# A change to a kernel

A Trainium2 kernel in raw Bass. Each change is traced through the code before it is run; then its result is given, and at the end why.

## The inputs

From the reference program:

~~~python
kernel_name = 'mk_seq_preln_d1_jaxref_r8_2a67a3'
~~~

The reference program's inputs, by name, type and shape:

~~~text
L0_attn_x: float32 [1, 2048, 128]
L0_attn_Wq: float32 [128, 128]
L0_attn_bq: float32 [128]
L0_attn_Wk: float32 [128, 128]
L0_attn_bk: float32 [128]
L0_attn_Wv: float32 [128, 128]
L0_attn_bv: float32 [128]
L0_attn_Wo: float32 [128, 128]
L0_attn_bo: float32 [128]
L0_attn_decay_params: float32 [16, 2]
L0_attn_mix_weights: float32 [16, 2]
L0_ffn_Wr: float32 [128, 8]
L0_ffn_br: float32 [8]
L0_ffn_W1: float32 [8, 128, 512]
L0_ffn_b1: float32 [8, 512]
L0_ffn_W2: float32 [8, 512, 128]
L0_ffn_b2: float32 [8, 128]
~~~

## The kernel

This version passes the check below. Parts that the changes do not touch are left out, as marked.

~~~python
from contextlib import ExitStack
import numpy as np
import concourse.bass as bass
from concourse import mybir
ALU = mybir.AluOpType
ACT = mybir.ActivationFunctionType
AX = mybir.AxisListType
F32 = mybir.dt.float32
BF16 = mybir.dt.bfloat16
F16 = mybir.dt.float16
P = 128
S = 2048
E = 128
H, D, N = 16, 8, 2
T = S // P
QB = 512
NB = S // QB
BT = QB // P
X, F = 8, 512
FC = F // P
EPS = 1e-5
TOP_P = 0.8
WIDTHS = (1024, 512, 256, 128)
LV = len(WIDTHS)
V = LV + 1
ROWS = N * D
PAIRS = ((0, 0), (0, 1), (1, 0), (1, 1), (0, 2), (2, 0))
KR = len(PAIRS) * ROWS
SH = KR + 3
ASLOTS, BSLOTS, PSLOTS = 3, 3, 6
U = 3
STEPS_IN_LOOP = 12
GROUP = 4
LAG = 3
EARLY = 2
AHEAD = 20
UNITS = T * NB
MAXIMA_SUMS = 2
def block_pieces(own, other, tile):
    if own != other:
        v = 0 if own // 2 != other // 2 else 1
        return [(v, 0, QB)]
    a = tile % BT
    return [(2, 256 * (1 - a // 2), 256), (3, 128 * (a ^ 1), 128), (V - 1, 128 * a, 128)]
def key_order(block):
    diag = [BT * block + a for a in range(BT)]
    rest = [j for j in range(T) if j // BT != block]
    out = []
    for a in range(BT):
        out += rest[3 * a:3 * a + 2] + [diag[a]] + rest[3 * a + 2:3 * a + 3]
    return out
def diagonals(n):
    return sum(key_order(u // T)[u % T] // BT == u // T for u in range(n))
def build_program(nc, a, out):
    ctx = ExitStack()
    with ctx:
        def sb(name, shape, dt=F32):
            return ctx.enter_context(nc.sbuf_tensor(name, shape, dt))
        def sem(name):
            return ctx.enter_context(nc.semaphore(name))
# ... lines 61 to 63 left out
        identb = sb("identb", [P, P], BF16)
# ... lines 65 to 80 left out
        rstd = sb("rstd", [P, T])
        wst = sb("wst", [P, 2 * ROWS])
        base = sb("base", [P, QB])
        xs = sb("xs", [P, V, QB])
        parts = sb("parts", [P, 3, V, QB], BF16)
        stage = [sb(f"stage{s}", [P, 2, V, S], BF16) for s in range(U)]
        masks = sb("masks", [P, U, P])
        maske = sb("maske", [P, 2, P])
        vals = sb("vals", [P, T, H, D])
        vh = sb("vh", [P, U, T, 32])
        probs = sb("probs", [P, PSLOTS, QB])
        pvs = sb("pvs", [P, 2, QB])
        mx = sb("mx", [P, T * NB])
        nm = sb("nm", [P, 2, T])
        nmp = sb("nmp", [P, 3, T], BF16)
        nmT = sb("nmT", [3 * T, P], BF16)
        ou = sb("ou", [P, T, D + 1])
        rz = sb("rz", [P, T])
        SA = [ctx.enter_context(nc.psum_tensor(f"SA{i}", [P, QB], F32)) for i in range(ASLOTS)]
        SB = [ctx.enter_context(nc.psum_tensor(f"SB{i}", [P, QB], F32)) for i in range(BSLOTS)]
        PV = ctx.enter_context(nc.psum_tensor("PV", [P, QB], F32))
        MISC = ctx.enter_context(nc.psum_tensor("MISC", [P, QB], F32))
        in_x = [sem(f"in_x{i}") for i in range(NB)]
        in_c = sem("in_c")
        in_rest = sem("in_rest")
# ... lines 106 to 122 left out
        maske_ready = sem("maske_ready")
        xs_ready = sem("xs_ready")
        high_ready = sem("high_ready")
        pool_chain = sem("pool_chain")
        parts_ready = sem("parts_ready")
        mask_ready = sem("mask_ready")
        staged = [sem(f"staged{s}") for s in range(U)]
        shifted = [sem(f"shifted{s}") for s in range(U)]
        a_made = sem("a_made")
        a_free = sem("a_free")
# ... lines 133 to 158 left out
        class Turn:
            def __init__(self, eng, index, value):
                self.eng, self.index, self.value = eng, index, value
        def count(it, per_head, n):
            if it is None:
                return n
            it.eng.reg_add(it.value, it.index * (U * per_head), n)
            return it.value
        def apart(eng):
            eng.sem_inc(passed, 1)
        def head(it, k):
            return k if it is None else it.index * U + k
        def gathered(it, k):
            return count(it, 16 * 2 * len(PAIRS) * NB // U, (k // U + 1) * (16 * 2 * len(PAIRS) * NB))
        def shifts(it, k):
            return count(it, 16 * 3 * V // U, (k // U + 1) * (16 * 3 * V))
        def turns(eng, body):
            value = eng.alloc_register("wait_value")
            with eng.Fori(0, STEPS_IN_LOOP // U) as index:
                body(Turn(eng, index, value), range(U))
            body(None, range(STEPS_IN_LOOP, H))
        def builds(it, k):
            return it is not None or k + U < H
        def timeline(it, heads):
            units = [(k, n) for k in heads for n in range(UNITS)]
            seq = []
            for u in range(len(units) + LAG + 3):
                if u < len(units):
# ... lines 187 to 190 left out
                    if ahead:
                        seq.append(("a", k, n))
                    if n == UNITS - AHEAD + 3 and (it is not None or k + 1 < H):
                        seq.append(("maxima", k, 0))
                    if n == 10 and builds(it, k):
                        seq.append(("base", k, 0))
                if u >= LAG and u - LAG < len(units) and (u - LAG) % GROUP == GROUP - 1:
                    k, n = units[u - LAG]
                    seq.append(("pv", k, n // GROUP))
# ... lines 200 to 202 left out
                if w >= 0 and w < len(units) and w % T == T - 1:
                    k, n = units[w]
                    seq.append(("sum", k, n // T))
            return seq
        def widen(ap, n):
            return ap.unsqueeze(2).broadcast_to([P, T, n])
        f0 = stage[0][:, :, :, :].rearrange("p a v s -> p (a v s)").bitcast(F32)
        f1 = stage[1][:, :, :, :].rearrange("p a v s -> p (a v s)").bitcast(F32)
        f2 = stage[2][:, :, :, :].rearrange("p a v s -> p (a v s)").bitcast(F32)
        FW = X * F
        x = f2[:, 0:T * E].rearrange("p (t e) -> p t e", e=E)
        x1 = vals[:].rearrange("p t h d -> p t (h d)")
        w1 = f1[:, 0:FW].rearrange("p (x f) -> p x f", x=X)
        w2 = f1[:, FW:2 * FW].rearrange("p (x c h) -> p x c h", x=X, c=FC)
        gates = [(f0, f2)[i // 2][:, (i % 2) * X * QB:(i % 2 + 1) * X * QB].rearrange("p (x q) -> p x q", x=X)
# ... lines 218 to 241 left out
        def _(sp):
# ... lines 243 to 245 left out
            for dst, name in ((ident, "c_ident"), (groups, "c_groups"), (cols, "c_cols"), (dec, "dec"), (mixw, "mix"), (bqk, "bqk"),
                              (wqk, "wqk"), (wv, "wv"), (bvo, "bvo"), (absd, "c_absd"), (dist, "c_dist"),
                              (wo, "wo")):
                src = a[name]
                sp.dma_start(dst[:], src).then_inc(in_c, 16)
            for s in range(U):
                sp.dma_start(stage[s][KR:P, 1, :, :], a["c_rest"]).then_inc(in_rest, 16)
            for s in range(U):
                if s == U - 1:
                    sp.wait_ge(normed, T)
                sp.dma_start(stage[s][SH:P, 0, :, :], a["c_rest"][SH - KR:]).then_inc(in_rest, 16)
            def gather(it, k):
                s = k % U
                sp.wait_ge(parts_ready, count(it, 2, 2 * (k + 1)))
                for side in range(2):
                    for c, pair in enumerate(PAIRS):
                        for i in range(NB):
                            p0 = 2 * ROWS * i + ROWS * side
                            sp.dma_start(stage[s][ROWS * c:ROWS * (c + 1), side, :, QB * i:QB * (i + 1)],
                                         parts[p0:p0 + ROWS, pair[side], :, :]).then_inc(staged[s], 16)
            def maxima_rows(it, k):
                s = k % U
                sp.wait_ge(nmT_ready, count(it, 1, k + 1))
                apart(sp)
                for part in range(3):
                    for v in range(V):
                        sp.dma_start(
                            stage[s][KR + part:KR + part + 1, 0, v, :].rearrange("o (t q) -> o t q", q=P),
                            nmT[T * part:T * (part + 1), :]).then_inc(shifted[s], 16)
            for h in range(U):
                gather(None, h)
            maxima_rows(None, 0)
            def turn(it, heads):
                for k in heads:
                    if it is not None or k + 1 < H:
                        maxima_rows(it, k + 1)
                    sp.wait_ge(exp_done, count(it, UNITS, UNITS * (k + 1) + BSLOTS))
                    apart(sp)
                    if builds(it, k):
                        gather(it, k + U)
            turns(sp, turn)
            sp.wait_ge(mask_ready, 2 * H)
            sp.dma_start(x1, a["x"].rearrange("(t p) e -> p t e", p=P)).then_inc(x1_in, 16)
            sp.dma_start(w1, a["w1"]).then_inc(w1_in, 16)
            sp.dma_start(w2, a["w2"]).then_inc(w2_in, 16)
            sp.dma_start(b1v, a["b1"]).then_inc(w1_in, 16)
            sp.dma_start(wrv, a["wr"]).then_inc(w1_in, 16)
            sp.dma_start(brv, a["br"]).then_inc(w1_in, 16)
            sp.dma_start(b2v, a["b2"]).then_inc(w1_in, 16)
            sp.dma_start(tiev, a["c_tie"]).then_inc(w1_in, 16)
            sp.wait_ge(gT_ready, 4)
            sp.dma_start(a["scratch"], gateT[0:X, :]).then_inc(g_out, 16)
            sp.wait_ge(g_out, 16)
            for i in range(NB):
                sp.dma_start(gates[i], a["scratch"][:, QB * i:QB * (i + 1)].unsqueeze(0)
                             .broadcast_to([P, X, QB])).then_inc(g_in, 16)
            for i in range(NB):
                sp.wait_ge(y_done, i + 1)
                sp.dma_start(out[QB * i:QB * (i + 1), :].rearrange("(t p) e -> p t e", p=P),
                             x1[:, BT * i:BT * (i + 1), :]).then_inc(stored, 16)
            sp.wait_ge(stored, 16 * NB)
        @block.gpsimd
        def _(pool):
# ... lines 309 to 315 left out
            def build(it, k):
                hd = head(it, k)
                done = [0]
                def link(ins):
                    done[0] += 1
                    ins.then_inc(pool_chain, 1)
                    pool.wait_ge(pool_chain, count(it, 8, 8 * k + done[0]))
                if it is not None or k >= 1:
                    pool.wait_ge(base_made, count(it, 1, k))
                apart(pool)
                pool.tensor_copy(wst[:], wqk[:, bass.ds(hd, 1), :]).then_inc(wst_ready, 1)
                pool.wait_ge(base_ready, count(it, 1, k + 1))
                link(pool.tensor_copy(mixh[:], mixt[:, bass.ds(hd, 1), :]))
                if it is not None or k >= 1:
                    pool.wait_ge(parts_ready, count(it, 2, 2 * k))
                apart(pool)
                pool.tensor_scalar(xs[:, V - 1, :], base[:], cols[:, 2:3], None, ALU.mult).then_inc(xs_ready, 1)
                link(pool.tensor_scalar(base[:], base[:], mixh[:, 0:1], None, ALU.mult))
                for v in range(LV):
                    pool.wait_ge(fac_ready, count(it, LV, LV * k + v + 1))
                    pool.tensor_tensor(xs[:, v, :], xs[:, v, :], base[:], ALU.mult).then_inc(xs_ready, 1)
                pool.wait_ge(high_ready, count(it, V, V * (k + 1)))
                halves = (slice(0, 2), slice(2, V))
                for vs in halves:
                    link(pool.tensor_tensor(xs[:, vs], xs[:, vs], parts[:, 0, vs], ALU.subtract))
                for vs in halves:
                    apart(pool)
                    link(pool.tensor_copy(parts[:, 1, vs], xs[:, vs]))
                for vs in halves:
                    pool.tensor_tensor(parts[:, 2, vs], xs[:, vs], parts[:, 1, vs], ALU.subtract)\
                        .then_inc(parts_ready, 1)
                pool.wait_ge(maske_ready, count(it, 1, k + 1))
                for n in range(N):
                    apart(pool)
                    link(pool.tensor_scalar(maske[:, n, :], maske[:, n, :], mixh[:, n + 1:n + 2], None, ALU.mult))
                if it is not None or k >= U:
                    pool.wait_ge(pv_used, count(it, UNITS, UNITS * (k - U + 1) + PSLOTS))
                pool.tensor_tensor(masks[:, k % U, :], maske[:, 0, :], maske[:, 1, :], ALU.add).then_inc(mask_ready, 1)
                pool.tensor_copy(vh[:, k % U, :, 0:D], x1[:, :, bass.ds(hd * D, D)]).then_inc(mask_ready, 1)
            for h in range(U):
                build(None, h)
            def output(it, k):
                hd = head(it, k)
                pool.wait_ge(rz_ready, count(it, 1, k + 1))
                pool.tensor_tensor(
                    xn[:, :, bass.ds(hd * D, D)], ou[:, :, 0:D],
                    widen(rz[:], D), ALU.mult).then_inc(o_ready, 1)
            def turn(it, heads):
                for k in heads:
                    if builds(it, k):
                        build(it, k + U)
                    output(it, k)
            turns(pool, turn)
        @block.scalar
        def _(act):
# ... lines 371 to 378 left out
            for g in range(NB):
                act.wait_ge(transposed, g + 1)
                act.activation(xT[:, QB * g:QB * (g + 1)], (MISC, PV)[g % 2][:, :], ACT.Copy).then_inc(xT_ready, 1)
            act.wait_ge(tables, 1)
            def build(it, k):
                hd = head(it, k)
                act.wait_ge(base_made, count(it, 1, k + 1))
                if it is not None or k >= 1:
                    act.wait_ge(xs_ready, count(it, V, V * k))
                act.activation(base[:], MISC[:, :], ACT.Identity, bias=bqk[:, bass.ds(hd, 1)],
                               scale=cols[:, 0:1]).then_inc(base_ready, 1)
            def factor(it, k, v):
                if v == 0 and (it is not None or k >= 1):
                    act.wait_ge(parts_ready, count(it, 2, 2 * k))
                act.activation(xs[:, v, :], dist[:, QB * v:QB * (v + 1)], ACT.Exp,
                               scale=dec[:, bass.ds(head(it, k), 1)]).then_inc(fac_ready, 1)
            def high(it, k, v):
                order = (V - 1,) + tuple(range(LV))
                act.wait_ge(xs_ready, count(it, V, V * k + v + 1))
                if v == 0 and (it is not None or k >= 1):
                    act.wait_ge(staged[(k - 1) % U], gathered(it, k - 1))
                act.activation(parts[:, 0, order[v], :], xs[:, order[v], :], ACT.Copy).then_inc(high_ready, 1)
            def powers(it, k):
                if it is not None or k >= 1:
                    act.wait_ge(mask_ready, count(it, 2, 2 * k))
                act.activation(maske[:, 0, :], absd[:], ACT.Exp, scale=dec[:, bass.ds(head(it, k) * 2 + H, 1)])
                act.activation(maske[:, 1, :], absd[:], ACT.Exp,
                               scale=dec[:, bass.ds(head(it, k) * 2 + (H + 1), 1)]).then_inc(maske_ready, 1)
            for h in range(U):
                build(None, h)
                for v in range(LV):
                    factor(None, h, v)
                for v in range(V):
                    high(None, h, v)
                powers(None, h)
            def turn(it, heads):
                units = [(k, n) for k in heads for n in range(UNITS)]
                plain = diag = 0
                for u, (k, n) in enumerate(units):
                    i, r = divmod(n, T)
                    if n == 0:
                        plain, diag = (UNITS - T) * k, T * k
                    if key_order(i)[r] // BT == i:
                        diag += 1
                        act.wait_ge(b_diag, count(it, T, diag))
                    else:
                        plain += 1
                        act.wait_ge(b_plain, count(it, UNITS - T, plain))
                    if r == LAG - 1 and u > T:
                        evacuate(it, *((k, i - 1) if i else (k - 1, NB - 1)))
                    act.wait_ge(pv_used, count(it, UNITS, k * UNITS + n + 1))
                    act.activation(probs[:, (k * UNITS + n) % PSLOTS, :], SB[(k * UNITS + n) % BSLOTS][:, :],
                                   ACT.Exp).then_inc(exp_done, 1)
                    if builds(it, k):
                        if n == 13:
                            build(it, k + U)
                        if n in (15, 21, 23, 25):
                            factor(it, k + U, (15, 21, 23, 25).index(n))
                        if n in (29, 31, 37, 41, 45):
                            high(it, k + U, (29, 31, 37, 41, 45).index(n))
                        if n == 57:
                            powers(it, k + U)
                evacuate(it, heads[-1], NB - 1)
            def evacuate(it, k, i):
                act.wait_ge(pv_used, count(it, UNITS, k * UNITS + T * (i + 1) + PSLOTS))
                act.wait_ge(pvs_free, count(it, NB, k * NB + i + 1))
                act.activation(pvs[:, i % 2, :], PV[:, :], ACT.Copy).then_inc(pv_out, 1)
            turns(act, turn)
            for g in range(NB):
                act.wait_ge(oT_made, g + 1)
                act.activation(xT[:, QB * g:QB * (g + 1)], SA[g % 2][:, :], ACT.Copy).then_inc(oT_ready, 1)
            act.wait_ge(bn_done, 4 * T)
            act.activation(rstd[:], mv[:, :, 1], ACT.Sqrt, bias=cols[:, 4:5]).then_inc(sqrt_done, 1)
            for g in range(NB):
                act.wait_ge(transposed, NB + g + 1)
                act.activation(xT[:, QB * g:QB * (g + 1)], SA[g % 2][:, :], ACT.Copy).then_inc(xT_ready, 1)
            act.wait_ge(rt_step, 2)
            act.activation(lg[:], lg[:], ACT.Exp).then_inc(rt_act, 1)
            for g in range(NB):
                act.wait_ge(gT_made, g + 1)
                act.activation(gateT[0:X, QB * g:QB * (g + 1)], SB[g % 2][0:X, :], ACT.Copy).then_inc(gT_ready, 1)
            for i in range(NB):
                for u in range(X * FC):
# ... lines 462 to 466 left out
                act.wait_ge(h_free, X * FC * (i + 1))
                act.activation(yT[:, i, :], (PV, MISC)[i % 2][:, :], ACT.Copy).then_inc(y_out, 1)
        @block.tensor
        def _(pe):
# ... lines 471 to 473 left out
            for g in range(NB):
# ... lines 475 to 477 left out
                for t in range(BT):
                    mm = pe.transpose((MISC, PV)[g % 2][:, P * t:P * (t + 1)], xn[:, BT * g + t, :], ident[:])
                mm.then_inc(transposed, 1)
            for g in range(NB):
                pe.wait_ge(xT_ready, g + 1)
                for t in range(BT):
                    c = BT * g + t
                    mm = pe.matmul((SA[0], SA[1], SA[2], SB[0])[g][:, P * t:P * (t + 1)], xT[:, P * c:P * (c + 1)],
                                   wv[:], start=True, stop=True, skip_group_check=True)
                mm.then_inc(v_made, 1)
            def base_product(it, k):
                pe.wait_ge(wst_ready, count(it, 1, k + 1))
                for i in range(NB):
                    mm = pe.matmul(MISC[32 * i:32 * (i + 1), :], wst[:], xT[:, QB * i:QB * (i + 1)],
                                   start=True, stop=True, skip_group_check=True)
                mm.then_inc(base_made, 1)
            pe.wait_ge(xT_ready, NB)
            for h in range(U):
                if h:
                    pe.wait_ge(base_ready, h)
                base_product(None, h)
            def a_unit(it, k, n):
                i, b = divmod(n, NB)
                s = k % U
                g = (k * UNITS + n)
                pe.wait_ge(a_free, count(it, UNITS, g + 1))
                bank = SA[g % ASLOTS]
                for v, c0, cn in block_pieces(i // BT, b, i):
                    mm = pe.matmul(bank[:, c0:c0 + cn], stage[s][0:KR, 0, v, P * i:P * (i + 1)],
                                   stage[s][0:KR, 1, v, QB * b + c0:QB * b + c0 + cn],
                                   start=True, stop=True, skip_group_check=True)
                mm.then_inc(a_made, 1)
            def maxima(it, k):
                pe.wait_ge(nm_step, count(it, 5, 5 * (k + 1)))
                apart(pe)
                pe.transpose(MISC[:, :].bitcast(BF16)[0:3 * T, 0:P], nmp[:].rearrange("p a t -> p (a t)"), identb[:])\
                  .then_inc(nmT_made, 1)
            pe.wait_ge(in_rest, 16 * 2 * U)
            pe.wait_ge(staged[0], gathered(None, 0))
            for n in range(UNITS):
                a_unit(None, 0, n)
            pe.wait_ge(base_ready, U)
            maxima(None, 0)
            pe.wait_ge(staged[1], gathered(None, 1))
            for n in range(AHEAD):
                a_unit(None, 1, n)
            def turn(it, heads):
                for what, k, n in timeline(it, heads):
                    i, r = divmod(n, T)
                    s = k % U
                    if what == "b":
                        if n == 0:
                            pe.wait_ge(shifted[s], shifts(it, k))
                        j = key_order(i)[r]
                        g = k * UNITS + n
                        pe.wait_ge(exp_done, count(it, UNITS, g + 1))
                        bank = SB[g % BSLOTS]
                        for v, c0, cn in block_pieces(j // BT, i, j):
                            rows = KR if v == V - 1 else P
                            mm = pe.matmul(bank[:, c0:c0 + cn], stage[s][0:rows, 1, v, P * j:P * (j + 1)],
                                           stage[s][0:rows, 0, v, QB * i + c0:QB * i + c0 + cn],
                                           start=True, stop=True, skip_group_check=True)
                        mm.then_inc(b_raw if j // BT == i else b_plain, 1)
                    elif what == "shift":
                        j = key_order(i)[r]
                        if j // BT != i:
                            continue
                        pe.wait_ge(b_masked, count(it, T, k * T + diagonals(n) + 1))
                        c0 = P * (j % BT)
                        pe.matmul(SB[(k * UNITS + n) % BSLOTS][:, c0:c0 + P], stage[s][KR:SH, 1, 0, 0:P],
                                  stage[s][KR:SH, 0, 0, P * j:P * (j + 1)], start=False, stop=True,
                                  skip_group_check=True).then_inc(b_diag, 1)
                    elif what == "a":
                        m = n + AHEAD
                        if m == UNITS:
                            pe.wait_ge(staged[(k + 2) % U], gathered(it, k + 2))
                        a_unit(it, k + 1 + m // UNITS, m % UNITS)
                    elif what == "maxima":
# ... lines 556 to 561 left out
                    elif what == "pv":
# ... lines 563 to 565 left out
                        if r == 0:
                            pe.wait_ge(pv_out, count(it, NB, k * NB + i + 1))
                        pe.wait_ge(exp_done, count(it, UNITS, k * UNITS + GROUP * (n + 1) + BSLOTS))
                        for c in range(GROUP):
                            pe.matmul(PV[32 * c:32 * (c + 1), :], vh[:, s, key_order(i)[r + c], :],
# ... lines 571 to 573 left out
                    elif what == "sum":
# ... lines 575 to 581 left out
                        for t in range(BT):
                            mm = pe.matmul(MISC[:, (D + 1) * t:(D + 1) * (t + 1)], pvs[:, i % 2, P * t:P * (t + 1)],
                                           groups[:], start=True, stop=True, skip_group_check=True)
                        mm.then_inc(pvs_free, 1)
            turns(pe, turn)
            pe.wait_ge(o_ready, H + 1)
            for g in range(NB):
                if g >= 2:
                    pe.wait_ge(oT_ready, g - 1)
                for t in range(BT):
                    mm = pe.transpose(SA[g % 2][:, P * t:P * (t + 1)], xn[:, BT * g + t, :], ident[:])
                mm.then_inc(oT_made, 1)
            for g in range(NB):
                pe.wait_ge(oT_ready, g + 1)
                if g >= 2:
                    pe.wait_ge(x1_ready, g)
                for t in range(BT):
                    c = BT * g + t
                    mm = pe.matmul(SB[g % 2][:, P * t:P * (t + 1)], xT[:, P * c:P * (c + 1)], wo[:],
                                   start=True, stop=True, skip_group_check=True)
                mm.then_inc(wo_made, 1)
            for g in range(NB):
                pe.wait_ge(normed, T + BT * (g + 1))
                if g >= 2:
                    pe.wait_ge(xT_ready, NB + g - 1)
                for t in range(BT):
                    mm = pe.transpose(SA[g % 2][:, P * t:P * (t + 1)], xn[:, BT * g + t, :], ident[:])
                mm.then_inc(transposed, 1)
            pe.wait_ge(xT_ready, 2 * NB)
            pe.wait_ge(w1_in, 16 * 6)
            for t in range(T):
                mm = pe.matmul(SA[2][:, X * t:X * (t + 1)], xT[:, P * t:P * (t + 1)], wrv,
                               start=True, stop=True, skip_group_check=True)
            mm.then_inc(rt_made, 1)
            pe.wait_ge(rt_step, RT_STEPS)
            for g in range(NB):
                if g >= 2:
                    pe.wait_ge(gT_ready, g - 1)
                for t in range(BT):
                    mm = pe.transpose(SB[g % 2][0:X, P * t:P * (t + 1)], gate[:, BT * g + t, :], ident[:])
                mm.then_inc(gT_made, 1)
            pe.wait_ge(w2_in, 16)
            total = NB * X * FC
            def up_product(g):
                i, u = divmod(g, X * FC)
                e, c = divmod(u, FC)
                if g >= 3:
                    pe.wait_ge(up_scaled, g - 2)
                pe.matmul(SA[g % 3][:, :], w1[:, e, P * c:P * (c + 1)], xT[:, QB * i:QB * (i + 1)],
                          start=True, stop=True, skip_group_check=True).then_inc(up_made, 1)
            def down_product(g):
                i, u = divmod(g, X * FC)
# ... lines 634 to 642 left out
                mm = pe.matmul(bank[:, :], w2[:, e, c, :], hT[g % 4], start=False, stop=(u == X * FC - 1),
                               skip_group_check=True)
                mm.then_inc(h_free, 1)
            def y_transposes(i):
                pe.wait_ge(y_out, i + 1)
                if i >= 2:
                    pe.wait_ge(y_done, i - 1)
                for t in range(BT):
                    mm = pe.transpose(SB[i % 2][:, P * t:P * (t + 1)], yT[:, i, P * t:P * (t + 1)], ident[:])
                mm.then_inc(yT_made, 1)
            for g in range(total + 2):
                if g < total:
# ... lines 655 to 661 left out
        def _(dve):
            dve.sem_inc(a_free, ASLOTS)
            dve.sem_inc(ou_step, 1)
            def step_of(s, count, ins):
                count[0] += 1
                ins.then_inc(s, 1)
                dve.wait_ge(s, count[0])
# ... lines 669 to 685 left out
            dve.sem_inc(tables, 1)
            def layer_norm(src, part):
                for t in range(T):
                    if part == 0:
                        dve.wait_ge(in_x[t // BT], 16)
                    dve.bn_stats(stats[:, t, :], src[:, t, :]).then_inc(bn_done, 1)
                dve.wait_ge(bn_done, 2 * T * part + T)
                for t in range(T):
                    dve.bn_aggr(mv[:, t, :], stats[:, t, :]).then_inc(bn_done, 1)
                dve.wait_ge(sqrt_done, part + 1)
                dve.reciprocal(rstd[:], rstd[:]).then_inc(rstd_ready, 1)
                dve.wait_ge(rstd_ready, part + 1)
                for t in range(T):
                    dve.tensor_scalar(xn[:, t, :], src[:, t, :], mv[:, t, 0:1], rstd[:, t:t + 1],
                                      ALU.subtract, ALU.mult).then_inc(normed, 1)
            layer_norm(x, 0)
            for g in range(NB):
# ... lines 703 to 708 left out
            def a_mask(it, k, n):
                i, b = divmod(n, NB)
                if b != i // BT:
                    return
                g = k * UNITS + n
                dve.wait_ge(a_made, count(it, UNITS, g + 1))
                if n == 0:
                    dve.wait_ge(mask_ready, count(it, 2, 2 * (k + 1)))
                tile = SA[g % ASLOTS][:, P * (i % BT):P * (i % BT + 1)]
                dve.tensor_tensor(tile, tile, masks[:, k % U, :], ALU.mult).then_inc(a_masked, 1)
            def a_max(it, k, n):
                i, b = divmod(n, NB)
                g = k * UNITS + n
                if b == i // BT:
                    dve.wait_ge(a_masked, count(it, T, k * T + i + 1))
                else:
                    dve.wait_ge(a_made, count(it, UNITS, g + 1))
                dve.tensor_reduce(mx[:, n:n + 1], SA[g % ASLOTS][:, :], AX.X, ALU.max).then_inc(a_free, 1)
            def finish(it, k):
                c = [0]
                def link(ins):
                    c[0] += 1
                    ins.then_inc(nm_step, 1)
                    dve.wait_ge(nm_step, count(it, 5, 5 * k + c[0]))
                dve.wait_ge(a_free, count(it, UNITS, (k + 1) * UNITS + ASLOTS))
                link(dve.tensor_reduce(nm[:, 0, :], mx[:].rearrange("p (t b) -> p t b", b=NB), AX.X, ALU.max,
                                       negate=True))
                link(dve.tensor_copy(nmp[:, 0, :], nm[:, 0, :]))
                link(dve.tensor_tensor(nm[:, 1, :], nm[:, 0, :], nmp[:, 0, :], ALU.subtract))
                link(dve.tensor_copy(nmp[:, 1, :], nm[:, 1, :]))
                link(dve.tensor_tensor(nmp[:, 2, :], nm[:, 1, :], nmp[:, 1, :], ALU.subtract))
            def maxima_out(it, k):
                dve.wait_ge(nmT_made, count(it, 1, k + 1))
                if it is not None or k >= 1:
                    dve.wait_ge(shifted[(k - 1) % U], shifts(it, k - 1))
                dve.tensor_copy(nmT[:], MISC[:, :].bitcast(BF16)[0:3 * T, 0:P]).then_inc(nmT_ready, 1)
            def first_maxima():
                a_mask(None, 0, 0)
# ... lines 747 to 758 left out
            def mask(it, k, n):
                i, r = divmod(n, T)
                j = key_order(i)[r]
                if j // BT != i:
                    return
                c0 = P * (j % BT)
                tile = SB[(k * UNITS + n) % BSLOTS][:, c0:c0 + P]
                dve.wait_ge(b_raw, count(it, T, k * T + diagonals(n) + 1))
                dve.tensor_tensor(tile, tile, masks[:, k % U, :], ALU.mult).then_inc(b_masked, 1)
            def turn(it, heads):
                units = [(k, n) for k in heads for n in range(UNITS)]
                order = timeline(it, heads)
                ahead = [(k + 1 + (n + AHEAD) // UNITS, (n + AHEAD) % UNITS) for what, k, n in order if what == "a"]
                for u in range(EARLY):
                    mask(it, *units[u])
                a_mask(it, *ahead[0])
                for what, k, n in order:
                    if what == "b":
                        u = (k - heads[0]) * UNITS + n + EARLY
                        if u < len(units):
                            mask(it, *units[u])
                    elif what == "a":
                        m = n + AHEAD
                        u = (k - heads[0]) * UNITS + n + 1
                        if u < len(ahead):
                            a_mask(it, *ahead[u])
                        a_max(it, k + 1 + m // UNITS, m % UNITS)
                        if m == UNITS - 1:
                            finish(it, k + 1)
                    elif what == "maxima":
                        maxima_out(it, k + 1)
                    elif what == "sum":
                        i = n
                        dve.wait_ge(pvs_free, count(it, NB, k * NB + i + 3))
                        if i == 0:
                            dve.wait_ge(o_ready, count(it, 1, k + 1))
                        dve.tensor_copy(ou[:, BT * i:BT * (i + 1), :],
                                        MISC[:, 0:BT * (D + 1)].rearrange("p (t d) -> p t d", t=BT))\
                            .then_inc(ou_step, 1)
                        if i == NB - 1:
                            dve.wait_ge(ou_step, count(it, NB, NB * (k + 1) + 1))
                            dve.reciprocal(rz[:], ou[:, :, D]).then_inc(rz_ready, 1)
            turns(dve, turn)
            dve.wait_ge(x1_in, 16)
            dve.tensor_tensor(x1, x1, bvo[:, 1:2, :].broadcast_to([P, T, E]), ALU.add).then_inc(x1_ready, 1)
            dve.wait_ge(x1_ready, 1)
            for g in range(NB):
# ... lines 806 to 811 left out
            c = [0]
            def link(ins):
                step_of(rt_step, c, ins)
            dve.wait_ge(rt_made, 1)
            dve.wait_ge(w1_in, 16 * 6)
            dve.tensor_tensor(lg[:], SA[2][:, 0:T * X].rearrange("p (t x) -> p t x", x=X),
                              brv.unsqueeze(1).broadcast_to([P, T, X]), ALU.add).then_inc(lg_ready, 1)
            dve.wait_ge(lg_ready, 1)
            link(dve.tensor_reduce(rt1, lg[:], AX.X, ALU.max))
# ... lines 821 to 839 left out
            def add_y(i):
                dve.wait_ge(yT_made, i + 1)
                rows = x1[:, BT * i:BT * (i + 1), :]
                dve.tensor_tensor(rows, rows, SB[i % 2][:, :].rearrange("p (t e) -> p t e", e=E), ALU.add)\
                   .then_inc(y_done, 1)
# ... lines 845 to 857 left out
RT_STEPS = 16
def kernel(**inputs):
# ... lines 860 to 862 left out
    def everywhere(v):
        return np.broadcast_to(v, (P,) + v.shape)
    def qk_rows(q, k):
        q, k = (np.repeat(m.reshape(H, 1, D, -1), N, 1) for m in (q, k))
        return np.stack([q, k], 1).reshape(H, 2 * ROWS, -1)
    wqk = qk_rows(g["attn_Wq"], g["attn_Wk"]).transpose(2, 0, 1)
    bqk = np.tile(qk_rows(g["attn_bq"], g["attn_bk"])[:, :, 0].T, (NB, 1))
    dec = g["attn_decay_params"]
    by_row = np.tile(np.repeat(dec.T, D, 0), (2 * NB, 1))
    token = np.arange(S).reshape(NB, 1, QB)
# ... lines 873 to 883 left out
    arrays = {
# ... lines 885 to 896 left out
        "c_groups": np.tile(np.eye(2 * ROWS, D + 1, dtype=np.float32), (NB, 1)),
        "c_dist": np.broadcast_to(dist, (NB, 2 * ROWS, LV * QB)).reshape(P, LV * QB).astype(np.float16),
        "c_absd": np.abs(lane[:, None] - lane[None, :]).astype(np.float32),
        "c_rest": np.repeat([1.0, 0.0], (SH - KR, P - SH)).reshape(-1, 1, 1).repeat(V, 1).repeat(S, 2)
        .astype(mybir.dt.np(BF16)),
        "c_tie": everywhere(lower.astype(np.float32)),
    }
    nc = _bacc.Bacc("TRN2", target_bir_lowering=False, num_devices=1)
    aps, feed = {}, {}
    for name, v in arrays.items():
        feed[f"in_{name}"] = np.ascontiguousarray(v)
        aps[name] = nc.dram_tensor(f"in_{name}", v.shape, mybir.dt.from_np(v.dtype), kind="ExternalInput").ap()
    aps["scratch"] = nc.dram_tensor("scratch", (X, S), F32, kind="Internal").ap()
    out = nc.dram_tensor("out", (S, E), F32, kind="ExternalOutput").ap()
# ... lines 911 to 914 left out
~~~

## The check

Each version is built for the chip and then run in the instruction-level simulator with its race detector on. The run must end, and the outputs must be finite and agree with the reference within bounds. A version can fail by a data race, a semaphore race, a deadlock, NaN or inf, wrong values, a read of memory that it has not written, or a refusal by the build. The simulator fills memory that was never written with NaN and refuses most reads of bytes that still belong to an earlier tile.

## Change 1, to the kernel above

~~~diff
--- before.py
+++ after.py
@@ -24,7 +24,8 @@
 LV = len(WIDTHS)
 V = LV + 1
 ROWS = N * D
-PAIRS = ((0, 0), (0, 1), (1, 0), (1, 1), (0, 2), (2, 0))
+PAIRS = ((0, 0), (0, 1), (0, 2), (1, 0), (1, 1), (2, 0))
+RUNS = ((0, 3), (3, 2), (5, 1))
 KR = len(PAIRS) * ROWS
 SH = KR + 3
 ASLOTS, BSLOTS, PSLOTS = 3, 3, 6
@@ -34,7 +35,11 @@
 LAG = 3
 EARLY = 2
 AHEAD = 20
+BUILD_ORDER = (V - 1,) + tuple(range(LV))
+POOL_LINKS = 2 + N
 UNITS = T * NB
+BUILD_TICKS = (("base", (9,)), ("factor", (11, 13, 21, 23)), ("high", (25, 27, 29, 31, 37)),
+               ("middle", (39, 41, 43, 45, 53)), ("powers", (57,)))
 MAXIMA_SUMS = 2
 def block_pieces(own, other, tile):
     if own != other:
@@ -83,7 +88,7 @@
         base = sb("base", [P, QB])
         xs = sb("xs", [P, V, QB])
         parts = sb("parts", [P, 3, V, QB], BF16)
-        stage = [sb(f"stage{s}", [P, 2, V, S], BF16) for s in range(U)]
+        stage = [sb(f"stage{s}", [P, 2, NB, V, QB], BF16) for s in range(U)]
         masks = sb("masks", [P, U, P])
         maske = sb("maske", [P, 2, P])
         vals = sb("vals", [P, T, H, D])
@@ -92,7 +97,7 @@
         pvs = sb("pvs", [P, 2, QB])
         mx = sb("mx", [P, T * NB])
         nm = sb("nm", [P, 2, T])
-        nmp = sb("nmp", [P, 3, T], BF16)
+        nmp = sb("nmp", [P, NB, 3, BT], BF16)
         nmT = sb("nmT", [3 * T, P], BF16)
         ou = sb("ou", [P, T, D + 1])
         rz = sb("rz", [P, T])
@@ -123,6 +128,8 @@
         maske_ready = sem("maske_ready")
         xs_ready = sem("xs_ready")
         high_ready = sem("high_ready")
+        rest_ready = sem("rest_ready")
+        middle_ready = sem("middle_ready")
         pool_chain = sem("pool_chain")
         parts_ready = sem("parts_ready")
         mask_ready = sem("mask_ready")
@@ -169,9 +176,9 @@
         def head(it, k):
             return k if it is None else it.index * U + k
         def gathered(it, k):
-            return count(it, 16 * 2 * len(PAIRS) * NB // U, (k // U + 1) * (16 * 2 * len(PAIRS) * NB))
+            return count(it, 16 * 2 * len(RUNS) * NB // U, (k // U + 1) * (16 * 2 * len(RUNS) * NB))
         def shifts(it, k):
-            return count(it, 16 * 3 * V // U, (k // U + 1) * (16 * 3 * V))
+            return count(it, 16 * LV * NB // U, (k // U + 1) * (16 * LV * NB))
         def turns(eng, body):
             value = eng.alloc_register("wait_value")
             with eng.Fori(0, STEPS_IN_LOOP // U) as index:
@@ -192,7 +199,7 @@
                         seq.append(("a", k, n))
                     if n == UNITS - AHEAD + 3 and (it is not None or k + 1 < H):
                         seq.append(("maxima", k, 0))
-                    if n == 10 and builds(it, k):
+                    if n == 7 and builds(it, k):
                         seq.append(("base", k, 0))
                 if u >= LAG and u - LAG < len(units) and (u - LAG) % GROUP == GROUP - 1:
                     k, n = units[u - LAG]
@@ -206,9 +213,9 @@
             return seq
         def widen(ap, n):
             return ap.unsqueeze(2).broadcast_to([P, T, n])
-        f0 = stage[0][:, :, :, :].rearrange("p a v s -> p (a v s)").bitcast(F32)
-        f1 = stage[1][:, :, :, :].rearrange("p a v s -> p (a v s)").bitcast(F32)
-        f2 = stage[2][:, :, :, :].rearrange("p a v s -> p (a v s)").bitcast(F32)
+        f0 = stage[0][:].rearrange("p a b v q -> p (a b v q)").bitcast(F32)
+        f1 = stage[1][:].rearrange("p a b v q -> p (a b v q)").bitcast(F32)
+        f2 = stage[2][:].rearrange("p a b v q -> p (a b v q)").bitcast(F32)
         FW = X * F
         x = f2[:, 0:T * E].rearrange("p (t e) -> p t e", e=E)
         x1 = vals[:].rearrange("p t h d -> p t (h d)")
@@ -249,29 +256,30 @@
                 src = a[name]
                 sp.dma_start(dst[:], src).then_inc(in_c, 16)
             for s in range(U):
-                sp.dma_start(stage[s][KR:P, 1, :, :], a["c_rest"]).then_inc(in_rest, 16)
+                sp.dma_start(stage[s][KR:P, 1], a["c_rest"]).then_inc(in_rest, 16)
             for s in range(U):
                 if s == U - 1:
                     sp.wait_ge(normed, T)
-                sp.dma_start(stage[s][SH:P, 0, :, :], a["c_rest"][SH - KR:]).then_inc(in_rest, 16)
+                sp.dma_start(stage[s][SH:P, 0], a["c_rest"][SH - KR:]).then_inc(in_rest, 16)
             def gather(it, k):
                 s = k % U
-                sp.wait_ge(parts_ready, count(it, 2, 2 * (k + 1)))
-                for side in range(2):
-                    for c, pair in enumerate(PAIRS):
+                sp.wait_ge(parts_ready, count(it, V, V * (k + 1)))
+                for c, n in RUNS:
+                    for side in range(2):
                         for i in range(NB):
                             p0 = 2 * ROWS * i + ROWS * side
-                            sp.dma_start(stage[s][ROWS * c:ROWS * (c + 1), side, :, QB * i:QB * (i + 1)],
-                                         parts[p0:p0 + ROWS, pair[side], :, :]).then_inc(staged[s], 16)
+                            src = parts[p0:p0 + ROWS, 0:n, :, :] if side else \
+                                parts[p0:p0 + ROWS, PAIRS[c][0]:PAIRS[c][0] + 1, :, :].broadcast_to([ROWS, n, V, QB])
+                            sp.dma_start(stage[s][ROWS * c:ROWS * (c + n), side, i, :, :],
+                                         src).then_inc(staged[s], 16)
             def maxima_rows(it, k):
                 s = k % U
                 sp.wait_ge(nmT_ready, count(it, 1, k + 1))
                 apart(sp)
-                for part in range(3):
-                    for v in range(V):
-                        sp.dma_start(
-                            stage[s][KR + part:KR + part + 1, 0, v, :].rearrange("o (t q) -> o t q", q=P),
-                            nmT[T * part:T * (part + 1), :]).then_inc(shifted[s], 16)
+                for i in range(NB):
+                    for v in range(LV):
+                        sp.dma_start(stage[s][KR:SH, 0, i, v, :], nmT[3 * BT * i:3 * BT * (i + 1), :])\
+                            .then_inc(shifted[s], 16)
             for h in range(U):
                 gather(None, h)
             maxima_rows(None, 0)
@@ -319,7 +327,7 @@
                 def link(ins):
                     done[0] += 1
                     ins.then_inc(pool_chain, 1)
-                    pool.wait_ge(pool_chain, count(it, 8, 8 * k + done[0]))
+                    pool.wait_ge(pool_chain, count(it, POOL_LINKS, POOL_LINKS * k + done[0]))
                 if it is not None or k >= 1:
                     pool.wait_ge(base_made, count(it, 1, k))
                 apart(pool)
@@ -327,22 +335,19 @@
                 pool.wait_ge(base_ready, count(it, 1, k + 1))
                 link(pool.tensor_copy(mixh[:], mixt[:, bass.ds(hd, 1), :]))
                 if it is not None or k >= 1:
-                    pool.wait_ge(parts_ready, count(it, 2, 2 * k))
+                    pool.wait_ge(parts_ready, count(it, V, V * k))
                 apart(pool)
                 pool.tensor_scalar(xs[:, V - 1, :], base[:], cols[:, 2:3], None, ALU.mult).then_inc(xs_ready, 1)
                 link(pool.tensor_scalar(base[:], base[:], mixh[:, 0:1], None, ALU.mult))
                 for v in range(LV):
                     pool.wait_ge(fac_ready, count(it, LV, LV * k + v + 1))
                     pool.tensor_tensor(xs[:, v, :], xs[:, v, :], base[:], ALU.mult).then_inc(xs_ready, 1)
-                pool.wait_ge(high_ready, count(it, V, V * (k + 1)))
-                halves = (slice(0, 2), slice(2, V))
-                for vs in halves:
-                    link(pool.tensor_tensor(xs[:, vs], xs[:, vs], parts[:, 0, vs], ALU.subtract))
-                for vs in halves:
-                    apart(pool)
-                    link(pool.tensor_copy(parts[:, 1, vs], xs[:, vs]))
-                for vs in halves:
-                    pool.tensor_tensor(parts[:, 2, vs], xs[:, vs], parts[:, 1, vs], ALU.subtract)\
+                for n, v in enumerate(BUILD_ORDER):
+                    pool.wait_ge(high_ready, count(it, V, V * k + n + 1))
+                    pool.tensor_tensor(xs[:, v], xs[:, v], parts[:, 0, v], ALU.subtract).then_inc(rest_ready, 1)
+                for n, v in enumerate(BUILD_ORDER):
+                    pool.wait_ge(middle_ready, count(it, V, V * k + n + 1))
+                    pool.tensor_tensor(parts[:, 2, v], xs[:, v], parts[:, 1, v], ALU.subtract)\
                         .then_inc(parts_ready, 1)
                 pool.wait_ge(maske_ready, count(it, 1, k + 1))
                 for n in range(N):
@@ -389,15 +394,18 @@
                                scale=cols[:, 0:1]).then_inc(base_ready, 1)
             def factor(it, k, v):
                 if v == 0 and (it is not None or k >= 1):
-                    act.wait_ge(parts_ready, count(it, 2, 2 * k))
+                    act.wait_ge(parts_ready, count(it, V, V * k))
                 act.activation(xs[:, v, :], dist[:, QB * v:QB * (v + 1)], ACT.Exp,
                                scale=dec[:, bass.ds(head(it, k), 1)]).then_inc(fac_ready, 1)
             def high(it, k, v):
-                order = (V - 1,) + tuple(range(LV))
                 act.wait_ge(xs_ready, count(it, V, V * k + v + 1))
                 if v == 0 and (it is not None or k >= 1):
                     act.wait_ge(staged[(k - 1) % U], gathered(it, k - 1))
-                act.activation(parts[:, 0, order[v], :], xs[:, order[v], :], ACT.Copy).then_inc(high_ready, 1)
+                act.activation(parts[:, 0, BUILD_ORDER[v], :], xs[:, BUILD_ORDER[v], :], ACT.Copy).then_inc(high_ready, 1)
+            def middle(it, k, v):
+                act.wait_ge(rest_ready, count(it, V, V * k + v + 1))
+                act.activation(parts[:, 1, BUILD_ORDER[v], :], xs[:, BUILD_ORDER[v], :], ACT.Copy)\
+                    .then_inc(middle_ready, 1)
             def powers(it, k):
                 if it is not None or k >= 1:
                     act.wait_ge(mask_ready, count(it, 2, 2 * k))
@@ -410,6 +418,8 @@
                     factor(None, h, v)
                 for v in range(V):
                     high(None, h, v)
+                for v in range(V):
+                    middle(None, h, v)
                 powers(None, h)
             def turn(it, heads):
                 units = [(k, n) for k in heads for n in range(UNITS)]
@@ -430,14 +440,12 @@
                     act.activation(probs[:, (k * UNITS + n) % PSLOTS, :], SB[(k * UNITS + n) % BSLOTS][:, :],
                                    ACT.Exp).then_inc(exp_done, 1)
                     if builds(it, k):
-                        if n == 13:
-                            build(it, k + U)
-                        if n in (15, 21, 23, 25):
-                            factor(it, k + U, (15, 21, 23, 25).index(n))
-                        if n in (29, 31, 37, 41, 45):
-                            high(it, k + U, (29, 31, 37, 41, 45).index(n))
-                        if n == 57:
-                            powers(it, k + U)
+                        for task, when in BUILD_TICKS:
+                            if n in when:
+                                tasks = {"base": build, "factor": factor, "high": high, "middle": middle,
+                                         "powers": powers}
+                                which = (when.index(n),) if len(when) > 1 else ()
+                                tasks[task](it, k + U, *which)
                 evacuate(it, heads[-1], NB - 1)
             def evacuate(it, k, i):
                 act.wait_ge(pv_used, count(it, UNITS, k * UNITS + T * (i + 1) + PSLOTS))
@@ -496,6 +504,9 @@
                 if h:
                     pe.wait_ge(base_ready, h)
                 base_product(None, h)
+            def rows(s, used, side, v, token, n):
+                c0 = token % QB
+                return stage[s][0:used, side, token // QB, v, c0:c0 + n]
             def a_unit(it, k, n):
                 i, b = divmod(n, NB)
                 s = k % U
@@ -503,14 +514,14 @@
                 pe.wait_ge(a_free, count(it, UNITS, g + 1))
                 bank = SA[g % ASLOTS]
                 for v, c0, cn in block_pieces(i // BT, b, i):
-                    mm = pe.matmul(bank[:, c0:c0 + cn], stage[s][0:KR, 0, v, P * i:P * (i + 1)],
-                                   stage[s][0:KR, 1, v, QB * b + c0:QB * b + c0 + cn],
+                    mm = pe.matmul(bank[:, c0:c0 + cn], rows(s, KR, 0, v, P * i, P),
+                                   rows(s, KR, 1, v, QB * b + c0, cn),
                                    start=True, stop=True, skip_group_check=True)
                 mm.then_inc(a_made, 1)
             def maxima(it, k):
                 pe.wait_ge(nm_step, count(it, 5, 5 * (k + 1)))
                 apart(pe)
-                pe.transpose(MISC[:, :].bitcast(BF16)[0:3 * T, 0:P], nmp[:].rearrange("p a t -> p (a t)"), identb[:])\
+                pe.transpose(MISC[:, :].bitcast(BF16)[0:3 * T, 0:P], nmp[:].rearrange("p b a t -> p (b a t)"), identb[:])\
                   .then_inc(nmT_made, 1)
             pe.wait_ge(in_rest, 16 * 2 * U)
             pe.wait_ge(staged[0], gathered(None, 0))
@@ -533,9 +544,9 @@
                         pe.wait_ge(exp_done, count(it, UNITS, g + 1))
                         bank = SB[g % BSLOTS]
                         for v, c0, cn in block_pieces(j // BT, i, j):
-                            rows = KR if v == V - 1 else P
-                            mm = pe.matmul(bank[:, c0:c0 + cn], stage[s][0:rows, 1, v, P * j:P * (j + 1)],
-                                           stage[s][0:rows, 0, v, QB * i + c0:QB * i + c0 + cn],
+                            used = KR if v == V - 1 else P
+                            mm = pe.matmul(bank[:, c0:c0 + cn], rows(s, used, 1, v, P * j, P),
+                                           rows(s, used, 0, v, QB * i + c0, cn),
                                            start=True, stop=True, skip_group_check=True)
                         mm.then_inc(b_raw if j // BT == i else b_plain, 1)
                     elif what == "shift":
@@ -544,8 +555,8 @@
                             continue
                         pe.wait_ge(b_masked, count(it, T, k * T + diagonals(n) + 1))
                         c0 = P * (j % BT)
-                        pe.matmul(SB[(k * UNITS + n) % BSLOTS][:, c0:c0 + P], stage[s][KR:SH, 1, 0, 0:P],
-                                  stage[s][KR:SH, 0, 0, P * j:P * (j + 1)], start=False, stop=True,
+                        pe.matmul(SB[(k * UNITS + n) % BSLOTS][:, c0:c0 + P], stage[s][KR:SH, 1, 0, 0, 0:P],
+                                  stage[s][KR:SH, 0, i, 0, c0:c0 + P], start=False, stop=True,
                                   skip_group_check=True).then_inc(b_diag, 1)
                     elif what == "a":
                         m = n + AHEAD
@@ -733,10 +744,11 @@
                 dve.wait_ge(a_free, count(it, UNITS, (k + 1) * UNITS + ASLOTS))
                 link(dve.tensor_reduce(nm[:, 0, :], mx[:].rearrange("p (t b) -> p t b", b=NB), AX.X, ALU.max,
                                        negate=True))
-                link(dve.tensor_copy(nmp[:, 0, :], nm[:, 0, :]))
-                link(dve.tensor_tensor(nm[:, 1, :], nm[:, 0, :], nmp[:, 0, :], ALU.subtract))
-                link(dve.tensor_copy(nmp[:, 1, :], nm[:, 1, :]))
-                link(dve.tensor_tensor(nmp[:, 2, :], nm[:, 1, :], nmp[:, 1, :], ALU.subtract))
+                whole, rest = (nm[:, x, :].rearrange("p (b t) -> p b t", t=BT) for x in range(2))
+                link(dve.tensor_copy(nmp[:, :, 0, :], whole))
+                link(dve.tensor_tensor(rest, whole, nmp[:, :, 0, :], ALU.subtract))
+                link(dve.tensor_copy(nmp[:, :, 1, :], rest))
+                link(dve.tensor_tensor(nmp[:, :, 2, :], rest, nmp[:, :, 1, :], ALU.subtract))
             def maxima_out(it, k):
                 dve.wait_ge(nmT_made, count(it, 1, k + 1))
                 if it is not None or k >= 1:
@@ -897,8 +909,8 @@
         "c_groups": np.tile(np.eye(2 * ROWS, D + 1, dtype=np.float32), (NB, 1)),
         "c_dist": np.broadcast_to(dist, (NB, 2 * ROWS, LV * QB)).reshape(P, LV * QB).astype(np.float16),
         "c_absd": np.abs(lane[:, None] - lane[None, :]).astype(np.float32),
-        "c_rest": np.repeat([1.0, 0.0], (SH - KR, P - SH)).reshape(-1, 1, 1).repeat(V, 1).repeat(S, 2)
-        .astype(mybir.dt.np(BF16)),
+        "c_rest": np.repeat([1.0, 0.0], (SH - KR, P - SH)).reshape(-1, 1, 1, 1).repeat(NB, 1)
+        .repeat(V, 2).repeat(QB, 3).astype(mybir.dt.np(BF16)),
         "c_tie": everywhere(lower.astype(np.float32)),
     }
     nc = _bacc.Bacc("TRN2", target_bir_lowering=False, num_devices=1)
~~~

### Trace

1. Hunks in order.
- Constants: `PAIRS` is reordered; `RUNS`, `BUILD_ORDER`, `POOL_LINKS`, `BUILD_TICKS` are added.
- `stage` becomes `[P, 2, NB, V, QB]` and `nmp` becomes `[P, NB, 3, BT]`.
- New semaphores are `rest_ready` and `middle_ready`.
- `gathered` and `shifts` get new counts. `base` moves from tick 10 to tick 7. `f0`, `f1`, `f2` are re-viewed.
- SP: `c_rest` targets, `gather` with 24 DMAs, `maxima_rows` with 16 DMAs.
- Pool: link count, split subtractions, five `parts_ready` per head.
- ACT: `middle`, new ticks.
- PE: `rows`, the maxima transpose, the shift matmul.
- DVE: `finish`. Host: `c_rest` shape.

2. Sizes. `stage[s]` holds 2·4·5·512·2 = 40960 bytes per partition, as 2·5·2048·2 did. `nmp` still has 48 elements. SBUF does not grow.

3. Gather contents. Run (0,3), side 1, reads `parts[p0:p0+16, 0:3]`, order (row, part, 2560), into 48 partitions of 2560. Destination row 3r+j holds part j of row r. Side 0 broadcasts part 0, so row 3r+j holds part 0 of row r. The products are (0,0), (0,1), (0,2). Run (3,2) fills partitions 48–79 with (1,0), (1,1); run (5,1) fills 80–95 with (2,0). Rows are permuted against the old layout, but equally on both sides, and the matmul sums over them. Both access patterns keep the partition in dim 0; the repeat is on the source, which the Trainium skill allows. Shapes `[48, 5, 512]` and `[16, 3, 5, 512]` differ in rank but not in element count; the old `[1, 16, 128]` against `[16, 128]` also differed in rank. That leaves some risk about how the builder balances them.

4. Maxima rows. The transpose gives nmT row 12b + 4a + t. SP copies rows 12i..12i+11 to `stage[s][KR:SH, 0, i, v, :]`: partition 96+a gets four rows of 128, token order t·128+q. That is part a for block i. Only v 0..3 is written; b units with v = 4 use `used = KR`, so rows 96–98 of v = 4 are never read there. The shift matmul reads v 0, block i, c0 = P·(j%BT), and it runs only where j//BT == i, so it picks token P·j. The ones operand `stage[s][KR:SH, 1, 0, 0, 0:P]` comes from `c_rest`.

5. `rows` on PE. For tile 5: token 640, block 1, c0 128, 128 columns. For tile 15: block 3, c0 384. A moving piece starts at QB·b + c0 with c0+cn ≤ 512, so no slice crosses a block.

6. Staged counts. 2·3·4 = 24 DMAs, 384 per head. `16 * 2 * len(RUNS) * NB // U` is 128, and U·128 = 384 per turn. Exact.

7. Shift counts. 16·4·4 = 256 per head; `16 * LV * NB // U` is 256 // 3 = 85. `count` adds index·255, while the semaphore grows by 256 per turn. Index 0 waits for 256; index 1 waits for 511 where 512 is meant; index 2 for 766 of 768; index 3 for 1021 of 1024. The old 240 // 3 = 80 was exact. Does the shortfall admit an early pass? Each DMA carries `.then_inc(shifted[s], 16)`. With whole increments of 16, missing one DMA leaves 496 <511, 752 <766, 1008 <1021, so every DMA is still required. The Trainium skill says that on the chip a DMA's 16 arrives in unit steps, so 1021 could pass with up to three units missing. If the simulator applies each increment whole, the wait selects the same event as the exact one. In the tail, `it` is None and head 12 waits for 1280, exactly. The flaw remains as a risk.

8. Pool and ACT build chain. xs_ready order is V-1, 0, 1, 2, 3, matching `BUILD_ORDER`. `high` n waits for V·k+n+1; Pool subtract n waits for `high_ready` n+1; `middle` n waits for `rest_ready` n+1; the last subtract waits for `middle_ready` n+1. Pool reading its own xs write is therefore ordered through ACT. `parts[:, 1]` and `parts[:, 2]` of the next head are written after ACT's `high` v = 0 has waited for `staged[(k-1) % U]`, so no gather is still reading them. `factor` v = 0 and Pool's xs write wait for `parts_ready` V·k, after all xs readers. Links per head: mixh, base, two maske, which is 4 = `POOL_LINKS`.

9. Ticks. ACT tasks come at 9; 11, 13, 21, 23; 25, 27, 29, 31, 37; 39, 41, 43, 45, 53; 57. All are distinct and keep the prologue's order base, factor, high, middle, powers. Pool does all factor products before its first subtraction, and ACT's first `high` follows its last factor. No cycle. At tick 25 ACT waits for the gather of the preceding head, which SP issues after that head's slot frees; SP does not wait there on ACT's later work.

10. Base at 7. Timeline is partly left out; its range end suggests that the last sum of a head falls at about tick 5 of the next. Does PE deadlock or overwrite MISC at 7? PE waits for `wst_ready`; Pool makes wst after `output` of the previous head, which waits for `rz_ready`, which DVE raises after its last copy out of MISC. So the copy is ordered before the base product. If that sum is at 5, it precedes 7 on PE, and DVE's work before it needs only b units up to 7, issued by PE ahead of base if the omitted lines put them first, and earlier a units. ACT's base at tick 9 needs b of units up to 9, and b 8 follows the base on PE without needing `base_ready` by the printed lines. No cycle shows.

11. `finish`. Five links stay, matching the 5 in the counts. `whole` and `rest` are fp32 views `p b t`, and nmp slices `[P, 4, 4]` match them. The generator's `x` is local. All operands are SBUF.

12. `c_rest` on the host becomes (32, 4, 5, 512), equal to `stage[s][KR:P, 1]`; the slice from row 3 matches SH:P. `f0`, `f1`, `f2` stay full contiguous views.

13. Weighing. Values, layout and the new handshakes hold. The riskiest access is DVE's overwrite of nmT and PE's read of rows 96–98 behind the short `shifts` wait; `.then_inc(shifted[s], 16)`, in steps of 16, closes it, since 15 of 16 DMAs never reach 511, 766 or 1021. A detector that splits DMA increments would call a race instead, and the builder's treatment of the reshaped DMAs is the second doubt. The forecast is a pass.

Verdict before the run: it passes the check (chance of passing: 64 in 100).

### Result

The version failed with a semaphore race.

~~~text
SemaphoreRace: PE (I-10720) waits for semaphore $134 shifted0 >= 511, which can be met part-way through SP (I-278) (incremented it to 272), SP (I-279) (incremented it to 288), SP (I-280) (incremented it to 304), SP (I-281) (incremented it to 320), SP (I-282) (incremented it to 336), SP (I-283) (incremented it to 352), SP (I-284) (incremented it to 368), SP (I-285) (incremented it to 384), SP (I-286) (incremented it to 400), SP (I-287) (incremented it to 416), SP (I-288) (incremented it to 432), SP (I-289) (incremented it to 448), SP (I-290) (incremented it to 464), SP (I-291) (incremented it to 480), SP (I-292) (incremented it to 496), SP (I-293) (incremented it to 512): on hardware the wait may pass before all of it has landed.
~~~

## Trying a fix

Step 7 found this fault and argued it away. The message's `shifted0 >= 511` on PE is its index 1 wait; SP's sixteen increments, 272 to 512, are the second 256. `shifts` must ask for 512, so its per-turn stride must be given undivided, leaving the DMAs alone.

~~~diff
--- before.py
+++ after.py
@@ -167,9 +167,11 @@
             def __init__(self, eng, index, value):
                 self.eng, self.index, self.value = eng, index, value
-        def count(it, per_head, n):
+        def turn_count(it, per_turn, n):
             if it is None:
                 return n
-            it.eng.reg_add(it.value, it.index * (U * per_head), n)
+            it.eng.reg_add(it.value, it.index * per_turn, n)
             return it.value
+        def count(it, per_head, n):
+            return turn_count(it, U * per_head, n)
         def apart(eng):
             eng.sem_inc(passed, 1)
@@ -179,5 +181,5 @@
             return count(it, 16 * 2 * len(RUNS) * NB // U, (k // U + 1) * (16 * 2 * len(RUNS) * NB))
         def shifts(it, k):
-            return count(it, 16 * LV * NB // U, (k // U + 1) * (16 * LV * NB))
+            return turn_count(it, 16 * LV * NB, (k // U + 1) * (16 * LV * NB))
         def turns(eng, body):
             value = eng.alloc_register("wait_value")
~~~

Each slot's semaphore gains 256 per turn, and the waits become 256, 512, 768 and 1024, each the full total of its DMAs, for PE and for DVE's wait before `nmT` is rewritten. All other counts keep their values; `gathered` was exact at 384. No memory or instruction is added. The remaining risk is a second fault later in the loop, perhaps in the new build ticks or around `MISC`, which the early stop hid. A pass is likelier. Chance of passing: 80 in 100.

The patched version passed the check.

The run confirms that a per-turn stride of 256 in `shifts` cures the race and that no later fault stops the check; the patched version was not run on a chip. It keeps all of the change and adds no wait. The forecast's list ends at 1024 because it covers the loop; in the tail slot 0 reaches 1280 and 1536. `gathered` still divides by `U`, exact only while 384 is a multiple of 3, and could use `turn_count` too.

## Why change 1 failed

The rule comes from the message and from the Trainium skill's DMA page, "Why a DMA increments its semaphore by 16 and not by 1": a DMA's 16 arrives in parts, and only the full count means that all data landed. Before the change 16 · 3 · `V` was 240, a multiple of `U`, so the division lost nothing. On a chip PE could read rows 96 to 98 with one engine's share still missing (not run).

The trace in hindsight. Step 7 had the fault and kept it only as a risk. It rested on "If the simulator applies each increment whole, the wait selects the same event as the exact one". That premise was never tested, and the same step had just set down that the increments arrive in unit steps. By that rule the wait can pass with part of one of the DMAs missing, and the check includes semaphore races; the printed code, with `count` and `U`, was enough to show it. Step 13 repeats the mistake with "closes it, since 15 of 16 DMAs never reach 511", which counts whole DMAs rather than landed engines.

Step 7's later values, 766 of 768 and 1021 of 1024, are right for the later turns. Step 3's doubt about the ranks of the DMA shapes did not come true: the patched version keeps those DMAs and passes. Step 6's 128 and 384 are correct.

To carry over. When a change alters how many DMAs feed a semaphore, recompute every wait on it through any integer division, and require each threshold to be the full total of the DMAs whose data it needs; one unit short can already be a race. A whole total is safe only where every increment that it does not count is ordered after the wait, or after the increments that it counts.
